# A change to a kernel

A Trainium2 kernel in raw Bass. Each change is traced through the code before it is run; then its result is given, and at the end why.

## The inputs

From the reference program:

~~~python
kernel_name = 'mk_flamingo_gated_d2_seqx_r8_19c38b'
~~~

The reference program's inputs, by name, type and shape:

~~~text
x: float32 [8, 128, 512]
ctx_4096: float32 [8, 128, 512]
mask_1x1xSxS2_ff0: float32 [1, 1, 128, 128]
g_xattn: float32 [2]
g_ffn: float32 [2]
L0_xattn_q_proj_w: float32 [4096, 512]
L0_xattn_k_proj_w: float32 [1024, 512]
L0_xattn_v_proj_w: float32 [1024, 512]
L0_xattn_o_proj_w: float32 [512, 4096]
L0_xattn_q_norm_w: float32 [128]
L0_xattn_k_norm_w: float32 [128]
L0_ffn_up: float32 [16, 32, 128]
L0_ffn_down: float32 [16, 128, 32]
L0_ffn_perm: int32 [512]
L1_xattn_Wt: float32 [128, 128]
L1_xattn_Wp: float32 [128, 128]
L1_xattn_Wg: float32 [128, 128]
L1_xattn_Wz: float32 [128, 16]
L1_xattn_gn_w: float32 [128]
L1_xattn_gn_b: float32 [128]
L1_ffn_gate_w: float32 [8, 512]
L1_ffn_gate_b: float32 [8]
L1_ffn_expert_w: float32 [8, 512, 512]
L1_ffn_expert_b: float32 [8, 512]
~~~

## The kernel

This version passes the check below. Parts that the changes do not touch are left out, as marked.

~~~python
from contextlib import ExitStack
import concourse.bass as bass
from concourse.bass import IndirectOffsetOnAxis
from concourse import mybir
F32 = mybir.dt.float32
F32R = mybir.dt.float32r
I32 = mybir.dt.int32
ALU = mybir.AluOpType
ACT = mybir.ActivationFunctionType
LN_EXP_SET = "natural_log_exp_and_others"
AX_X = mybir.AxisListType.X
P = 128
B = 8
# ... lines 14 to 17 left out
HG = 4
# ... lines 19 to 39 left out
def reached(eng, sem, value):
    if not (isinstance(value, int) and value <= 0):
        eng.wait_ge(sem, value)
# ... lines 43 to 46 left out
def newton_rsqrt(eng, sem, count, half, seed, tmp, out, three_halves):
    eng.tensor_tensor(tmp, seed, seed, ALU.mult).then_inc(sem, 1)
    eng.wait_ge(sem, count + 1)
    eng.tensor_tensor(tmp, tmp, half, ALU.mult).then_inc(sem, 1)
    eng.wait_ge(sem, count + 2)
    eng.tensor_tensor(tmp, three_halves[:, 0:tmp.shape[1]], tmp, ALU.subtract).then_inc(sem, 1)
    eng.wait_ge(sem, count + 3)
    return eng.tensor_tensor(out, seed, tmp, ALU.mult)
# ... lines 55 to 87 left out
def project_kv(nc, d, s, block):
    with ExitStack() as ctx:
# ... lines 90 to 125 left out
        v_copied = m.sem("v_copied")
# ... lines 127 to 142 left out
        def _(sp):
# ... lines 144 to 156 left out
            for i in range(NU):
# ... lines 158 to 167 left out
                else:
                    sp.wait_ge(v_copied, i - NK + 1)
# ... lines 170 to 182 left out
        def _(act):
# ... lines 184 to 192 left out
            for i in range(NU):
# ... lines 194 to 208 left out
                else:
# ... lines 210 to 213 left out
                    act.activation(v_st[:, i % 2, :], kv_ps[i % 3][:, :], ACT.Copy).then_inc(v_copied, 1)
# ... lines 215 to 308 left out
        def _(pe):
            for i in range(NU):
                w, b = divmod(i, B)
                if i >= 3:
                    if i - 3 < NK:
                        pe.wait_ge(k_scaled, i - 2)
                    else:
                        pe.wait_ge(v_copied, i - 2 - NK)
# ... lines 317 to 325 left out
                    last = pe.matmul(kv_ps[i % 3][:, :], ctx_hi[:, kt, tok], lo, start=False, stop=(kt == KT - 1))
                last.then_inc(kv_done, 1)
                if 2 <= i < NK + 2:
                    n = i - 2
                    if n == 0:
                        pe.wait_ge(small_ld, 16 * 5)
                    pe.wait_ge(k_scaled, n + 1)
                    reached(pe, kT_copied, n - 1)
                    for h in range(HG):
                        last = pe.transpose(kT_ps[n % 2][:, h * P:(h + 1) * P], k_sb[:, n % 2, h * P:(h + 1) * P],
                                            s.ident[:, :])
                    last.then_inc(kT_done, 1)
                if XT0 <= i < XT0 + B:
                    n = i - XT0
                    pe.wait_ge(xln_done, n + 1)
                    reached(pe, xT_lo_done, n - 1)
                    for kt in range(KT):
                        last = pe.transpose(xT_ps[n % 2][:, kt * P:(kt + 1) * P], xln[:, n % 2, kt * P:(kt + 1) * P],
                                            s.ident[:, :])
                    last.then_inc(xT_done, 1)
        s.kv_sems = m.sems
        s.first_ld, s.wo0_ld, s.kT_stored, s.gates_ready = first_ld, wo_ld, kT_stored, gates_ready
        s.kv_w_lo_done, s.kv_xT_lo_done, s.kT_copied, s.v_copied = w_lo_done, xT_lo_done, kT_copied, v_copied
def attention(nc, d, s, block):
    with ExitStack() as ctx:
        m = Mem(nc, ctx)
        wq_raw, wo_raw = s.w_raw[:, 0, :, :], s.w_raw[:, 1, :, :]
        odd_hi, odd_lo = s.at("odd_hi", [P, 2, KT, D], 80, F32R), s.at("odd_lo", [P, 2, KT, D], 96, F32R)
        mv, xln2 = s.mv, s.hid
        wq_hi, wo_hi = [[w[:, i, :, :] for w in (s.w_hi, odd_hi)] for i in range(2)]
        wq_lo, wo_lo = [[w[:, i, :, :] for w in (s.w_lo, odd_lo)] for i in range(2)]
        kT, v_raw, mask = s.kT, s.v_raw, s.mask
        v_hi = m.sb("v_hi", [P, 4, P], F32R)
        v_lo = m.sb("v_lo", [P, 4, P], F32R)
        sq = s.at("q_sq", [P, HG, HALF], 118)
        qT_sb = m.sb("qT_sb", [P, 2, HG, HALF])
        same = m.sb("same_row", [P, ROWS])
        picked = m.sb("picked", [P, HG * HB, ROWS])
        p_sb = m.sb("p_sb", [P, 2, D])
        pT_hi = m.sb("pT_hi", [P, D], F32R)
        pT_lo = m.sb("pT_lo", [P, D], F32R)
        oT_hi = m.sb("oT_hi", [P, D], F32R)
        oT_lo = m.sb("oT_lo", [P, D], F32R)
        ss = m.sb("q_ss", [P, 2, HG * HB])
        lnss = m.sb("q_lnss", [P, 2, HG * HB])
        seed = m.sb("q_seed", [P, 2, HG * HB])
        val = m.sb("q_val", [P, 2, HG * HB])
        tmp = m.sb("q_tmp", [P, 2, HG * HB])
        rstd = m.sb("q_rstd", [P, 2, HG * HB])
        nmax = m.sb("nmax", [P, 2, HG])
        psum_ = m.sb("prob_sum", [P, 2, HG])
        rsum = m.sb("rsum", [P, 2, HG])
        qeps = m.sb("qeps", [P, 1])
        three_halves = m.sb("three_halves_q", [P, HG * HB])
        qeps_set, three_halves_set = m.sem("qeps_set"), m.sem("three_halves_q_set")
        mT_done, mT_copied = m.sem("mT_done"), s.mT_copied
        wq_ld, wo_ld = m.sem("wq_ld"), m.sem("wo_ld")
        kT_ld = [m.sem(f"kT_ld{i}") for i in range(2)]
        v_ld = [m.sem(f"v_ld{i}") for i in range(2)]
        wq_hi_done, wo_hi_done = m.sem("wq_hi_done"), m.sem("wo_hi_done")
        wq_lo_done, wo_lo_done = m.sem("wq_lo_done"), m.sem("wo_lo_done")
        x_step, xval_done = m.sem("x1_step"), s.xval2_done
        xln_ln, xseed_done, xnewton, xrstd_done = s.xln2_ln, s.xseed2_done, s.xnewton2, s.xrstd2_done
        xln_done, xT_done, xT_copied = s.xln2_done, s.xT2_done, s.xT2_copied
        v_hi_done, v_lo_done = m.sem("v_hi_done"), m.sem("v_lo_done")
        q_done, squared = m.sem("q_done"), m.sem("q_squared")
        ss_done, same_done, picked_done = m.sem("ss_done"), m.sem("same_row_done"), m.sem("ss_picked")
        sumsq_done, ln_done, seed_done = m.sem("q_sumsq"), m.sem("q_ln"), m.sem("q_seeded")
        newton, rstd_done = m.sem("q_newton"), m.sem("q_rstd_done")
        half_done = m.sem("q_half_done")
        qT_copied = m.sem("qT_copied")
        s_done, masked, max_done = m.sem("s_done"), m.sem("masked"), m.sem("max_done")
        exp_done, rsum_done, p_done = m.sem("exp_done"), m.sem("rsum_done"), m.sem("p_done")
        pT_done, pT_hi_done, pT_lo_done = m.sem("pT_done"), m.sem("pT_hi_done"), m.sem("pT_lo_done")
        pv_done, oT_hi_done, oT_lo_done = m.sem("pv_done"), m.sem("oT_hi_done"), m.sem("oT_lo_done")
        o_done, acc_done = m.sem("o_done"), m.sem("acc_done")
        s.stage_sems = m.sems
        s.q_done, s.o_done, s.acc_done, s.pT_lo_done, s.oT_lo_done = q_done, o_done, acc_done, pT_lo_done, oT_lo_done
        xT_ps, z_ps = [s.ps[i] for i in (0, 1, 4, 5)], [s.ps[i] for i in (0, 3, 0, 1)]
        def after(u, b, g, last):
# ... lines 406 to 415 stand in the diff
            for b in range(2, B):
                step(-1, 1, b)
            for b in range(B):
                step(0, 0, b)
            with eng.Fori(0, (G - 4) // 2) as r:
                for b in range(B):
                    step(2 * r + 1, 1, b)
                for b in range(B):
                    step(2 * r + 2, 0, b)
            for g in range(G - 3, G):
                for b in range(B):
                    step(g, g % 2, b)
            for b in range(4):
                step(G, 0, b)
        LN2_LAST = {HB - 1: slice(0, HB), HB + 1: slice(HB, HB + 2), B - 1: slice(HB + 2, B)}
        C45 = LN2_LAST[HB + 1]
        def unit_of(b):
            return b // HB, b % HB, slice(b // HB * HALF, (b // HB + 1) * HALF)
        @block.sync
        def _(sp):
            def loads(g):
                def v_half(c):
                    reached(sp, v_hi_done, 8 * g - 4 + 4 * c)
                    reached(sp, v_lo_done, 8 * g - 4 + 4 * c)
                    sp.dma_start(v_raw[:, 4 * c:4 * c + 4, :], d.v_scr[g, :, 4 * c:4 * c + 4, :])\
                        .then_inc(v_ld[c], 16)
                def kT_half(c):
                    reached(sp, s_done, 8 * g - 4 + 4 * c)
                    sp.dma_start(kT[:, c * HALF:(c + 1) * HALF], d.kT_scr[g, :, c * HALF:(c + 1) * HALF])\
                        .then_inc(kT_ld[c], 16)
                reached(sp, wo_lo_done, 4 * g)
                sp.dma_start(wo_raw[:, :, :], d.wo[g, :, :, :]).then_inc(wo_ld, 16)
                if isinstance(g, int) and g == 1:
                    sp.dma_start(s.exp_b[:, :], d.exp_b).then_inc(s.exp_b_ld, 16)
                v_half(0)
                kT_half(0)
                if not (isinstance(g, int) and g == G - 1):
                    load_wq(g + 1)
                fill(g)
                v_half(1)
                kT_half(1)
            def load_wq(g):
                reached(sp, wq_lo_done, 4 * g - 4)
                sp.dma_start(wq_raw[:, :, :], d.wq[g, :, :, :]).then_inc(wq_ld, 16)
            def fill(e):
                sp.dma_start(d.sorted_x[e].rearrange("(p k) n -> p (k n)", p=P), d.empty).then_inc(s.filled, 16)
            sp.wait_ge(s.kv_w_lo_done, 5 * KT)
            load_wq(1)
            for q in range(2):
                sp.wait_ge(s.v_stored[q], 16 * B)
            loads(1)
            with sp.Fori(2, G - 1) as g:
                loads(g)
            loads(G - 1)
            for dst, src in ((s.gate_w[:, :, :], d.gate_w), (s.gate_b[:, :], d.gate_b), (s.eid[:, :], d.eid),
                             (s.rows_before[:, :], d.rows_before), (s.upto[:, :, :], d.upto), (s.base[:, :], d.base),
                             (s.extra_row[:, :], d.extra_row), (s.token[:, :], d.token), (s.fold[:, :], d.fold)):
                sp.dma_start(dst, src).then_inc(s.gate_ld, 16)
            fill(0)
            sp.wait_ge(s.exp_b_split, 2)
            sp.dma_start(d.exp_b2[0], s.exp_b_hi[:, :].bitcast(F32)).then_inc(s.exp_b_stored, 16)
            sp.dma_start(d.exp_b2[1], s.exp_b_lo[:, :].bitcast(F32)).then_inc(s.exp_b_stored, 16)
            sp.wait_ge(q_done, 8 * G - 8)
            sp.wait_ge(o_done, 8 * G - 8)
            sp.dma_start(s.ctx_nat[:, :, :], d.ctx).then_inc(s.ctx_nat_ld, 16)
        @block.scalar
        def _(act):
            act.wait_ge(s.first_ld[0], 48)
            act.wait_ge(s.wo0_ld, 16)
            act.wait_ge(qeps_set, 1)
            def oT_split(u, b, g, odd):
                act.wait_ge(pv_done, u + 1)
                reached(act, o_done, u)
                act.activation(oT_hi[:, :], oT_ps[:, :], ACT.Copy).then_inc(oT_hi_done, 1)
            def exps(u, b, g, odd):
                act.wait_ge(max_done, u + 1)
                for h in range(HG):
                    last = act.activation(p_sb[:, b % 2, h * P:(h + 1) * P], p_sb[:, b % 2, h * P:(h + 1) * P],
                                          ACT.Exp, bias=nmax[:, b % 2, h:h + 1],
                                          accum_out=psum_[:, b % 2, h:h + 1])
                last.then_inc(exp_done, 1)
            def qT_copy(u, b, g, odd):
                c, h, _ = unit_of(b)
                act.wait_ge(q_done, u + 1)
                reached(act, s_done, u - h - 4)
                act.activation(qT_sb[:, c, h, :], q_ps[b % 2][:, :], ACT.Copy).then_inc(qT_copied, 1)
            def square(u, b, g, odd):
                reached(act, ss_done, 2 * g + b // HG)
                act.activation(sq[:, b % HG, :], q_ps[b % 2][:, :], ACT.Square).then_inc(squared, 1)
            def pT_split(u, b, g, odd):
                act.wait_ge(pT_done, u + 1)
                reached(act, pv_done, u)
                act.activation(pT_hi[:, :], pT_ps[:, :], ACT.Copy).then_inc(pT_hi_done, 1)
            def wq_split(kt):
                def stage(u, b, g, odd):
                    if b or (isinstance(g, int) and g == 0):
                        return
                    act.wait_ge(wq_ld, 16 * g)
                    reached(act, q_done, 8 * g - 8)
                    act.activation(wq_hi[odd][:, kt, :], wq_raw[:, kt, :], ACT.Copy).then_inc(wq_hi_done, 1)
                return stage
            def wo_split(h):
                def stage(u, b, g, odd):
                    if b:
                        return
                    reached(act, wo_ld, 16 * g)
                    reached(act, o_done, 8 * g - 8)
                    act.activation(wo_hi[odd][:, h, :], wo_raw[:, h, :], ACT.Copy).then_inc(wo_hi_done, 1)
                return stage
            def v_split(u, b, g, odd):
                reached(act, v_ld[b // 4], 16 * g)
                reached(act, pv_done, u - 3)
                act.activation(v_hi[:, b % 4, :], v_raw[:, b, :], ACT.Copy).then_inc(v_hi_done, 1)
            def q_seed(u, b, g, odd):
                c, h, _ = unit_of(b)
                if h < HG - 1:
                    return
                act.wait_ge(sumsq_done, 2 * g + c + 1)
                reached(act, rstd_done, 2 * g + c - 1)
                act.activation(lnss[:, c, :], ss[:, c, :], ACT.Ln, bias=qeps[:, 0:1]).then_inc(ln_done, 1)
                act.wait_ge(ln_done, 2 * g + c + 1)
                act.activation(seed[:, c, :], lnss[:, c, :], ACT.Exp, scale=-0.5).then_inc(seed_done, 1)
            def split_bias(u, b, g, odd):
                if isinstance(g, int) and g == 0 and b == B - 2:
                    act.wait_ge(s.exp_b_ld, 16)
                    act.activation(s.exp_b_hi[:, :], s.exp_b[:, :], ACT.Copy).then_inc(s.exp_b_split, 1)
            def seed_ln2(u, b, g, odd):
                if after(u, b, g, HB - 1):
                    act.wait_ge(xval_done, 1)
                    act.activation(s.xtmp[:, 0:HB], s.xval[:, 0:HB], ACT.Ln, scale=2.0).then_inc(xln_ln, 1)
                    act.wait_ge(xln_ln, 1)
                    act.activation(s.xseed[:, 0:HB], s.xtmp[:, 0:HB], ACT.Exp, scale=-0.5).then_inc(xseed_done, 1)
            def seed_ln2_45(u, b, g, odd):
                if after(u, b, g, HB + 1):
                    act.wait_ge(xval_done, 2)
                    act.activation(s.xtmp[:, C45], s.xval[:, C45], ACT.Ln, scale=2.0).then_inc(xln_ln, 1)
                    act.wait_ge(xln_ln, 2)
                    act.activation(s.xseed[:, C45], s.xtmp[:, C45], ACT.Exp, scale=-0.5).then_inc(xseed_done, 1)
            def copy_xT4(u, b, g, odd):
                if after(u, b, g, HB + 1):
                    act.wait_ge(xT_done, HB + 1)
                    act.activation(s.xT2[:, :, HB * P:(HB + 1) * P], blocks(xT_ps[2][:, :]), ACT.Copy)\
                        .then_inc(xT_copied[1], 1)
            def copy_xT(u, b, g, odd):
                if after(u, b, g, HB - 1):
                    act.wait_ge(s.exp_b_stored, 32)
                    for n in (0, 1, 2):
                        act.wait_ge(xT_done, n + 1)
                        act.activation(s.xT2[:, :, n * P:(n + 1) * P], blocks(xT_ps[n][:, :]), ACT.Copy)\
                            .then_inc(xT_copied[1], 1)
            def copy_z(*bs):
                for n in bs:
                    act.wait_ge(s.z_done, n + 1)
                    act.activation(s.z[:, n, :], z_ps[n][:, :], ACT.Copy).then_inc(s.z_copied[1], 1)
            def copy_z01(u, b, g, odd):
                if after(u, b, g, B - 2):
                    copy_z(0, 1)
            def copy_z23(u, b, g, odd):
                if after(u, b, g, B - 1):
                    copy_z(2, 3)
            weights = [(wq_split(kt), 10 - kt) for kt in range(KT)] + [(wo_split(h), 4 - h) for h in range(HG)]
# ... lines 577 to 583 stand in the diff
                pool.wait_ge(v_hi_done, u + 1)
                pool.tensor_tensor(v_lo[:, b % 4, :], v_raw[:, b, :], v_hi[:, b % 4, :].bitcast(F32), ALU.subtract)\
                    .then_inc(v_lo_done, 1)
            def normalize(u, b, g, odd):
                pool.wait_ge(rsum_done, u + 1)
                pool.tensor_tensor(blocks(p_sb[:, b % 2, :]), blocks(p_sb[:, b % 2, :]),
                                   per_block(rsum[:, b % 2, :], P), ALU.mult).then_inc(p_done, 1)
            def wq_split(kt):
                def stage(u, b, g, odd):
                    if b or (isinstance(g, int) and g == 0):
                        return
                    pool.wait_ge(wq_hi_done, 4 * g - 3 + kt)
                    pool.tensor_tensor(wq_lo[odd][:, kt, :], wq_raw[:, kt, :], wq_hi[odd][:, kt, :].bitcast(F32),
                                       ALU.subtract).then_inc(wq_lo_done, 1)
                return stage
            def wo_split(h):
                def stage(u, b, g, odd):
                    if b:
                        return
                    pool.wait_ge(wo_hi_done, 4 * g + h + 1)
                    pool.tensor_tensor(wo_lo[odd][:, h, :], wo_raw[:, h, :], wo_hi[odd][:, h, :].bitcast(F32),
                                       ALU.subtract).then_inc(wo_lo_done, 1)
                return stage
            def q_rstd(u, b, g, odd):
                c, h, _ = unit_of(b)
                if h < HG - 1:
                    return
                pool.wait_ge(half_done, 2 * g + c + 1)
                pool.wait_ge(seed_done, 2 * g + c + 1)
                reached(pool, rstd_done, 2 * g + c)
                reached(pool, masked, u - 7)
                newton_rsqrt(pool, newton, 3 * (2 * g + c), val[:, c, :], seed[:, c, :], tmp[:, c, :],
                             rstd[:, c, :], three_halves).then_inc(rstd_done, 1)
            def normalise_x(n):
                pool.tensor_scalar(xln2[:, n, :], s.x[:, n, :], mv[:, n, 0:1], s.xrstd[:, n:n + 1],
                                   ALU.subtract, ALU.mult).then_inc(xln_done[0], 1)
            def rstd_ln2(u, b, g, odd):
                if after(u, b, g, HB - 1):
                    pool.wait_ge(xseed_done, 1)
                    newton_rsqrt(pool, xnewton, 0, s.xval[:, 0:HB], s.xseed[:, 0:HB], s.xtmp[:, 0:HB],
                                 s.xrstd[:, 0:HB], s.c15).then_inc(xrstd_done, 1)
                    pool.wait_ge(xrstd_done, 1)
                    pool.wait_ge(q_done, 8 * G - 8)
                    pool.wait_ge(o_done, 8 * G - 8)
                    for n in (0, 1):
                        normalise_x(n)
            def rstd_ln2_45(u, b, g, odd):
                if after(u, b, g, HB + 1):
                    pool.wait_ge(xseed_done, 2)
                    newton_rsqrt(pool, xnewton, 3, s.xval[:, C45], s.xseed[:, C45], s.xtmp[:, C45], s.xrstd[:, C45],
# ... lines 634 to 640 stand in the diff
            weights = [(wq_split(kt), 10 - kt) for kt in range(KT)] + [(wo_split(h), 4 - h) for h in range(HG)]
            run(pool, weights + [(q_rstd, 4), (v_split, 2), (normalize, 0)],
                [(v_split, 2), (normalize, 0), (q_rstd, 4), (rstd_ln2, -3), (rstd_ln2_45, -3)])
        @block.vector
        def _(dve):
            for i in range(2):
                dve.wait_ge(s.kT_stored[i], 16 * B)
            dve.wait_ge(s.first_ld[2], 48)
            dve.wait_ge(s.gates_ready, 1)
            dve.memset(qeps[:, :], P * EPS).then_inc(qeps_set, 1)
            dve.memset(s.ones[:, :], 1.0).then_inc(s.ones_set, 1)
            dve.memset(s.gate_c[:, :, :], 0.0).then_inc(s.ones_set, 1)
            dve.memset(s.zero[:, :], 0.0).then_inc(s.ones_set, 1)
            dve.wait_ge(s.ones_set, 3)
            dve.tensor_copy(s.ones_r[:, :], s.ones[:, :]).then_inc(s.ones_set, 1)
            for k in range(EXTRA):
                dve.memset(s.steps[:, k:k + 1], float(P * (k + 1))).then_inc(s.ones_set, 1)
            dve.tensor_reduce(same[:, :], s.ident[:, :].rearrange("p (q t) -> p t q", t=ROWS), axis=AX_X, op=ALU.add)\
                .then_inc(same_done, 1)
            dve.wait_ge(same_done, 1)
            dve.wait_ge(mT_done, 1)
            dve.tensor_copy(s.mT[:, :], oT_ps[:, 0:P]).then_inc(mT_copied, 1)
            def oT_split(u, b, g, odd):
                dve.wait_ge(oT_hi_done, u + 1)
                dve.tensor_tensor(oT_lo[:, :], oT_ps[:, :], oT_hi[:, :].bitcast(F32), ALU.subtract)\
                    .then_inc(oT_lo_done, 1)
            def mask_max(u, b, g, odd):
                c, bb, _ = unit_of(b)
                dve.wait_ge(s_done, u + 1)
                if bb == 0:
                    dve.wait_ge(rstd_done, 2 * g + c + 1)
                reached(dve, pT_done, u - 1)
                for h in range(HG):
                    cols = slice(h * P, (h + 1) * P)
                    last = dve.scalar_tensor_tensor(out=p_sb[:, b % 2, cols], in0=s_ps[:, cols],
                                                    scalar=rstd[:, c, h * HB + bb:h * HB + bb + 1], in1=mask[:, :],
                                                    op0=ALU.mult, op1=ALU.add)
                last.then_inc(masked, 1)
                dve.wait_ge(masked, u + 1)
                dve.tensor_reduce(nmax[:, b % 2, :], blocks(p_sb[:, b % 2, :]), axis=AX_X, op=ALU.max,
                                  negate=True).then_inc(max_done, 1)
            def pick_sums(u, b, g, odd):
                c, h, _ = unit_of(b)
                if h < HG - 1:
                    return
                half = 2 * g + c
                dve.wait_ge(ss_done, half + 1)
                reached(dve, sumsq_done, half)
                dve.tensor_tensor(picked[:, :, :], blocks(ss_ps[:, :], HG * HB),
                                  same[:, :].unsqueeze(1).to_broadcast([P, HG * HB, ROWS]), ALU.mult).then_inc(picked_done, 1)
                dve.wait_ge(picked_done, half + 1)
                reached(dve, ln_done, half - 1)
                dve.tensor_reduce(ss[:, c, :], picked[:, :, :], axis=AX_X, op=ALU.add).then_inc(sumsq_done, 1)
            def q_half(u, b, g, odd):
                c, h, _ = unit_of(b)
                if h < HG - 1:
                    return
                dve.wait_ge(sumsq_done, 2 * g + c + 1)
                reached(dve, rstd_done, 2 * g + c - 1)
                dve.tensor_scalar(val[:, c, :], ss[:, c, :], 0.5, 0.5 * P * EPS, ALU.mult, ALU.add).then_inc(half_done, 1)
            def p_recip(u, b, g, odd):
                dve.wait_ge(exp_done, u + 1)
                reached(dve, p_done, u - 1)
                dve.reciprocal(rsum[:, b % 2, :], psum_[:, b % 2, :]).then_inc(rsum_done, 1)
            def pT_split(u, b, g, odd):
                dve.wait_ge(pT_hi_done, u + 1)
                dve.tensor_tensor(pT_lo[:, :], pT_ps[:, :], pT_hi[:, :].bitcast(F32), ALU.subtract)\
                    .then_inc(pT_lo_done, 1)
            def accumulate(u, b, g, odd):
                dve.wait_ge(o_done, u + 1)
                reached(dve, acc_done, u)
                dve.scalar_tensor_tensor(out=s.x[:, b, :], in0=o_ps[b % 2][:, :], scalar=s.tgates[:, 0:1],
                                         in1=s.x[:, b, :], op0=ALU.mult, op1=ALU.add).then_inc(acc_done, 1)
            def x_stats(u, b, g, odd):
                if isinstance(g, int) and g == G - 1:
                    dve.wait_ge(acc_done, u + 1)
                    layernorm_stats(dve, s, b, x_step, 2 * b).then_inc(x_step, 1)
                    if b in LN2_LAST:
                        layernorm_var(dve, s, x_step, 2 * (b + 1), LN2_LAST[b]).then_inc(xval_done, 1)
            def split_bias(u, b, g, odd):
                if isinstance(g, int) and g == 0 and b == B - 1:
                    dve.wait_ge(s.exp_b_split, 1)
                    dve.tensor_tensor(s.exp_b_lo[:, :], s.exp_b[:, :], s.exp_b_hi[:, :].bitcast(F32), ALU.subtract)\
                        .then_inc(s.exp_b_split, 1)
            def copy_xT(u, b, g, odd):
                if after(u, b, g, HB - 1):
                    dve.wait_ge(s.exp_b_stored, 32)
                    for n in (3,):
                        dve.wait_ge(xT_done, n + 1)
                        dve.tensor_copy(s.xT2[:, :, n * P:(n + 1) * P], blocks(xT_ps[n][:, :])).then_inc(xT_copied[0], 1)
            def normalise_ln2(u, b, g, odd):
                if after(u, b, g, HB - 1):
                    dve.wait_ge(xrstd_done, 1)
                    dve.wait_ge(q_done, 8 * G - 8)
                    dve.wait_ge(o_done, 8 * G - 8)
                    for n in (2, 3):
                        dve.tensor_scalar(xln2[:, n, :], s.x[:, n, :], mv[:, n, 0:1], s.xrstd[:, n:n + 1],
                                          ALU.subtract, ALU.mult).then_inc(xln_done[1], 1)
            def normalise_ln2_45(u, b, g, odd):
                if after(u, b, g, HB + 1):
                    dve.wait_ge(xrstd_done, 2)
                    for n in (HB, HB + 1):
                        dve.tensor_scalar(xln2[:, n, :], s.x[:, n, :], mv[:, n, 0:1], s.xrstd[:, n:n + 1],
                                          ALU.subtract, ALU.mult).then_inc(xln_done[1], 1)
            def copy_xT5(u, b, g, odd):
                if after(u, b, g, HB + 1):
                    dve.wait_ge(xT_done, HB + 2)
                    dve.tensor_copy(s.xT2[:, :, (HB + 1) * P:(HB + 2) * P], blocks(xT_ps[3][:, :])).then_inc(xT_copied[0], 1)
# ... lines 749 to 755 stand in the diff
                c, bb, _ = unit_of(b)
                pe.wait_ge(qT_copied, u - bb + HG)
                if bb == 0:
                    reached(pe, kT_ld[c], 16 * g)
                reached(pe, masked, u)
                for h in range(HG):
                    last = pe.matmul(s_ps[:, h * P:(h + 1) * P], qT_sb[:, c, h, bb * P:(bb + 1) * P],
                                     kT[:, b * P:(b + 1) * P], start=True, stop=True)
# ... lines 764 to 769 stand in the diff
                for kt in range(KT):
                    if b == 0 and not (isinstance(g, int) and g == 0):
                        pe.wait_ge(wq_lo_done, 4 * g - 3 + kt)
                    hi, lo = wq_hi[odd][:, kt, head], wq_lo[odd][:, kt, head]
                    xh, xl = s.xT_hi[:, kt, toks], s.xT_lo[:, kt, toks]
                    pe.matmul(q_ps[b % 2][:, :], hi, xh, start=(kt == 0), stop=False)
                    pe.matmul(q_ps[b % 2][:, :], hi, xl, start=False, stop=False)
                    last = pe.matmul(q_ps[b % 2][:, :], lo, xh, start=False, stop=(kt == KT - 1))
                last.then_inc(q_done, 1)
            def sum_squares(u, b, g, odd):
                if b % HG < HG - 1:
                    return
                pe.wait_ge(squared, u + 1)
                pe.wait_ge(s.ones_set, 1)
                reached(pe, picked_done, 2 * g + b // HG)
                heads = sq.rearrange("p h (b q t) -> p h b q t", q=P // ROWS, t=ROWS)
                for q in range(P // ROWS):
                    last = pe.matmul(ss_ps[q * ROWS:(q + 1) * ROWS, :], s.ones[:, 0:ROWS], heads[:, :, :, q, :],
                                     start=True, stop=True)
                last.then_inc(ss_done, 1)
            def p_transpose(u, b, g, odd):
                pe.wait_ge(p_done, u + 1)
                reached(pe, pT_lo_done, u)
                for h in range(HG):
                    last = pe.transpose(pT_ps[:, h * P:(h + 1) * P], p_sb[:, b % 2, h * P:(h + 1) * P],
                                        s.ident[:, :])
                last.then_inc(pT_done, 1)
            def o_proj(u, b, g, odd):
                pe.wait_ge(oT_lo_done, u + 1)
                reached(pe, acc_done, u - 1)
                if after(u, b, g, B - 3):
                    pe.wait_ge(s.z_copied[1], 2)
                for h in range(HG):
                    if b == 0:
                        pe.wait_ge(wo_lo_done, 4 * g + h + 1)
                    oh, ol = oT_hi[:, h * P:(h + 1) * P], oT_lo[:, h * P:(h + 1) * P]
                    pe.matmul(o_ps[b % 2][:, :], oh, wo_hi[odd][:, h, :], start=(h == 0), stop=False)
                    pe.matmul(o_ps[b % 2][:, :], ol, wo_hi[odd][:, h, :], start=False, stop=False)
                    last = pe.matmul(o_ps[b % 2][:, :], oh, wo_lo[odd][:, h, :], start=False, stop=(h == HG - 1))
                last.then_inc(o_done, 1)
            def values(u, b, g, odd):
                pe.wait_ge(pT_lo_done, u + 1)
                pe.wait_ge(v_lo_done, u + 1)
                if isinstance(u, int) and u == 0:
                    pe.wait_ge(mT_copied, 1)
                reached(pe, oT_lo_done, u)
                pe.matmul(oT_ps[:, :], v_hi[:, b % 4, :], pT_hi[:, :], start=True, stop=False)
                pe.matmul(oT_ps[:, :], v_lo[:, b % 4, :], pT_hi[:, :], start=False, stop=False)
                pe.matmul(oT_ps[:, :], v_hi[:, b % 4, :], pT_lo[:, :], start=False, stop=True).then_inc(pv_done, 1)
            def transpose_x(u, b, g, odd):
                if after(u, b, g, HB - 1):
                    pe.wait_ge(s.z_copied[1], 1)
                    pe.wait_ge(squared, UNITS)
                    pe.wait_ge(qT_copied, UNITS)
                    pe.wait_ge(picked_done, UNITS // HG)
                    pe.wait_ge(masked, UNITS)
                    for n in range(HB):
                        pe.wait_ge(xln_done[n // 2], n % 2 + 1)
                        for kt in range(KT):
                            last = pe.transpose(xT_ps[n][:, kt * P:(kt + 1) * P], xln2[:, n, kt * P:(kt + 1) * P],
                                                s.ident[:, :])
                        last.then_inc(xT_done, 1)
            def transpose_x45(u, b, g, odd):
                if after(u, b, g, HB + 1):
                    pe.wait_ge(xT_copied[1], 3)
                    pe.wait_ge(xT_copied[0], 1)
                    for n in (HB, HB + 1):
                        pe.wait_ge(xln_done[1], n - 1)
                        for kt in range(KT):
                            last = pe.transpose(xT_ps[n - 2][:, kt * P:(kt + 1) * P], xln2[:, n, kt * P:(kt + 1) * P],
                                                s.ident[:, :])
                        last.then_inc(xT_done, 1)
            def z_product(n):
                pe.matmul(z_ps[n][:, :], s.mT[:, :], s.ctx_nat[:, n, :], start=True, stop=True).then_inc(s.z_done, 1)
            def z01(u, b, g, odd):
                if after(u, b, g, B - 2):
                    pe.wait_ge(s.ctx_nat_ld, 16)
                    pe.wait_ge(squared, UNITS)
                    pe.wait_ge(qT_copied, UNITS)
                    pe.wait_ge(acc_done, u - 2)
                    z_product(0)
                    z_product(1)
            def z2(u, b, g, odd):
                if after(u, b, g, B - 1):
                    pe.wait_ge(xT_copied[1], 1)
                    z_product(2)
            def z3(u, b, g, odd):
                if after(u, b, g, B - 1):
                    pe.wait_ge(xT_copied[1], 2)
                    z_product(3)
            pe.wait_ge(s.first_ld[1], 48)
            pe.wait_ge(s.kv_w_lo_done, 5 * KT)
            pe.wait_ge(s.kv_xT_lo_done, B)
# ... lines 863 to 869 stand in the diff
def middle(nc, d, s, block):
    with ExitStack() as ctx:
        m = Mem(nc, ctx)
        mv, xval, xseed, xtmp, xrstd = s.mv, s.xval, s.xseed, s.xtmp, s.xrstd
        xshift = m.sb("xshift3", [P, B])
        hid, xln2 = s.hid, s.hid
        xT, yU, xg, yT = s.xT2, s.yU, s.xg, s.yT
        mT = s.mT
        zbn = m.sb("zbn", [P, B, 6])
        xln3, negm, yvar, yu = (m.sb(n, [P, B]) for n in ("xln3_ln", "neg_mean3", "yvar", "yu"))
        dev = m.sb("dev", [P, B])
        ctx_res, xln, prod = s.ctx_res, s.xln3, s.prod
        row, att, yval = m.sb("att_row", [P, B]), m.sb("att", [P, B]), m.sb("yval", [P, B])
        yln, yseed, ytmp, yrstd = (m.sb(n, [P, B]) for n in ("yln", "yseed", "ytmp", "yrstd"))
        xval_done, xln_ln, xseed_done = s.xval2_done, s.xln2_ln, s.xseed2_done
        newton, xrstd_done = s.xnewton2, s.xrstd2_done
        xln_done, xT_done, xT_copied = s.xln2_done, s.xT2_done, s.xT2_copied
        ctx_nat_ld = s.ctx_nat_ld
        xT_stored = [m.sem(f"xT2_stored{c}") for c in range(3)]
        gathered = [m.sem(f"xg_gathered{n}") for n in range(3 * KT)]
        up_done, gelu_done, down_done = m.sem("up_done"), m.sem("gelu_done"), m.sem("down_done")
        yT_copied = m.sem("yT_copied")
        scattered = [m.sem(f"yT_scattered{c}") for c in range(3)]
        yU_ld = [m.sem(f"yU_ld{i}") for i in range(3)]
        z_done, z_copied = s.z_done, s.z_copied
        g_done, g_copied = m.sem("g_done"), m.sem("g_copied")
        zbn_done, zmv_done, gmean_done = m.sem("zbn_done"), m.sem("zmv_done"), m.sem("gmean_done")
        dev_step, gvar_done, gvar_copied = m.sem("dev_step"), m.sem("gvar_done"), m.sem("gvar_copied")
        col_step = m.sem("col_step")
        y_done, x_done, xval3_done = m.sem("y_done"), m.sem("x2_done"), m.sem("xval3_done")
        bn_done, mv_done = m.sem("bn3_done"), m.sem("mv3_done")
        xln3_ln, xseed3_done, xrstd3_done = m.sem("xln3_ln"), m.sem("xseed3_done"), m.sem("xrstd3_done")
        newton4, negm_done = m.sem("newton_y"), m.sem("neg_mean3_done")
        newton3, xshift3_done, xln3_done = m.sem("newton3"), m.sem("xshift3_done"), m.sem("xln3_done")
        p_done, row_done, att_done = m.sem("pp_done"), m.sem("row_done"), m.sem("att_done")
        att_step, yval_done = m.sem("att_step"), m.sem("yval_done")
        yln_done, yseed_done, yrstd_done = m.sem("yln_done"), m.sem("yseed_done"), m.sem("yrstd_done")
        res_done, ctx_scaled, centred = m.sem("res_done"), m.sem("ctx_scaled"), m.sem("centred")
        s.res_done, s.centred, s.row_done, s.p_done, s.att_done = res_done, centred, row_done, p_done, att_done
        s.g_copied3, s.yrstd_done, s.xln3_done = g_copied, yrstd_done, xln3_done
        xT_ps, z_ps = {6: s.ps[0], 7: s.ps[1]}, {4: s.ps[6], 5: s.ps[7], 6: s.ps[2], 7: s.ps[3]}
        up_ps = [s.pairs[i] for i in (3, 2, 1)]
        yT_ps, g_ps = s.ps[0:2], s.ps[6:8]
        y_ps, p_ps, sm_ps = [s.ps[i] for i in (0, 2, 3)], [s.ps[i] for i in (4, 5, 0, 2)], s.ps[1]
        att_ps = s.ps[6]
        PACKS = 3 * KT
        C67 = slice(HB + 2, B)
        def pack(k):
            if k < KT:
                return k, slice(0, HALF)
            q, jt = divmod(k - KT, KT)
            return jt, slice(HALF + q * QTOK, HALF + (q + 1) * QTOK)
        def hidden(k, j):
            if k < KT:
                return hid[:, 4 * (k % 2) + 2 * j:4 * (k % 2) + 2 * j + 2, :]
            return hid[:, 2 * (k % 4):2 * (k % 4) + 2, :].rearrange("p a (c n) -> p (a c) n", n=QTOK)[:, 2 * j:2 * j + 2, :]
        def hidden_free(k):
            return 0 if k < 2 else k - 1 if k < KT else (k - KT) // 2 + 3 if k < 2 * KT else k - 3
        @block.sync
        def _(sp):
            for pair in range(HB):
                c = (0, 0, 1, 2)[pair]
                by_act, by_dve = ((2, 0), (3, 1), (4, 2), (0, 4))[pair]
                reached(sp, xT_copied[1], by_act)
                reached(sp, xT_copied[0], by_dve)
                lo = THIRDS[c][0] * P
                tok = slice(pair * QTOK, (pair + 1) * QTOK)
                sp.dma_start(d.xT_scr[c][:, tok.start - lo:tok.stop - lo].rearrange("(k p) n -> p k n", p=P),
                             xT[:, :, tok]).then_inc(xT_stored[c], 16)
            for c, (lo, hi) in enumerate(THIRDS):
                sp.wait_ge(scattered[c], 16 * KT)
                sp.dma_start(yU[:, :, lo * P:hi * P], d.yT_scr[c].rearrange("(k p) n -> p k n", p=P))\
                    .then_inc(yU_ld[c], 16)
            for e in (6, 7):
                sp.dma_start(s.exp_w[:, e, :, :], d.exp_w[e]).then_inc(s.exp_ld[e // 2], 16)
            sp.wait_ge(y_done, B)
            for e in (4, 5, 0, 1, 2, 3):
                sp.dma_start(s.exp_w[:, e, :, :], d.exp_w[e]).then_inc(s.exp_ld[e // 2], 16)
        @block.scalar
        def _(act):
# ... lines 950 to 1065 left out
        def _(dve):
# ... lines 1067 to 1072 left out
            def copy_xT(b):
# ... lines 1074 to 1089 left out
            copy_xT(6)
            copy_xT(7)
# ... lines 1092 to 1252 left out
def experts(nc, d, s, block):
    with ExitStack() as ctx:
# ... lines 1255 to 1291 left out
        def run(stages):
            last = max(-ahead for _, ahead in stages)
            first = max(ahead for _, ahead in stages)
            for i in range(-first, TILES + last):
                for stage, ahead in stages:
                    if 0 <= i + ahead < TILES:
                        stage(i + ahead)
# ... lines 1299 to 1319 left out
        def _(act):
# ... lines 1321 to 1366 left out
            run([(normalise, 2), (split_x, 1), (split_next_w, 3)])
# ... lines 1368 to 1396 left out
        def _(dve):
# ... lines 1398 to 1538 left out
            run([(split_x, 1), (add_y, -1), (split_next_w, 2)])
        @block.tensor
        def _(pe):
# ... lines 1542 to 1627 left out
            run([(transpose_tile, 1), (multiply, 0)])
class Names:
    pass
def flamingo(nc, a, out):
# ... lines 1632 to 1660 left out
    with ExitStack() as ctx:
# ... lines 1662 to 1710 left out
        with ExitStack() as stage:
            with ExitStack() as weights:
                w = Mem(nc, weights)
# ... lines 1714 to 1716 left out
                block = stage.enter_context(nc.Block())
# ... lines 1718 to 1783 left out
~~~

## The check

Each version is built for the chip and then run in the instruction-level simulator with its race detector on. The run must end, and the outputs must be finite and agree with the reference within bounds. A version can fail by a data race, a semaphore race, a deadlock, NaN or inf, wrong values, a read of memory that it has not written, or a refusal by the build. The simulator fills memory that was never written with NaN and refuses most reads of bytes that still belong to an earlier tile.

## Change 1, to the kernel above

~~~diff
--- before.py
+++ after.py
@@ -406,10 +406,11 @@
             return isinstance(g, int) and g == G - 1 and b == last
         q_ps, o_ps = s.ps[0:2], s.ps[2:4]
         ss_ps, s_ps, pT_ps, oT_ps = s.ps[4], s.ps[5], s.ps[6], s.ps[7]
-        def run(eng, stages, last_stages):
+        def run(eng, stages, last_stages, second=()):
             def step(g, odd, b):
                 last = isinstance(g, int) and 8 * g + b >= UNITS - QAHEAD
-                for stage, ahead in last_stages if last else stages:
+                fill = second and isinstance(g, int) and 8 * g + b == 1
+                for stage, ahead in last_stages if last else second if fill else stages:
                     u = 8 * g + b + ahead
                     if not isinstance(u, int) or 0 <= u < UNITS:
                         stage(u, (b + ahead) % B, g + (b + ahead) // B, (odd + (b + ahead) // B) % 2)
@@ -577,7 +578,8 @@
             run(act, [(oT_split, -2), (qT_copy, 5), (square, 5)] + weights
                 + [(exps, 0), (q_seed, 4), (pT_split, -1), (v_split, 2), (split_bias, 0)],
                 [(oT_split, -2), (qT_copy, 5), (square, 5), (pT_split, -1), (v_split, 2), (exps, 0), (q_seed, 4), (copy_z01, 0),
-                 (copy_xT, -4), (copy_z23, -2), (seed_ln2, -3), (seed_ln2_45, -3), (copy_xT4, -4)])
+                 (copy_xT, -4), (copy_z23, -2), (seed_ln2, -3), (seed_ln2_45, -3), (copy_xT4, -4)],
+                [(qT_copy, 5), (square, 5)] + weights + [(pT_split, -1), (exps, 0), (v_split, 2)])
         @block.gpsimd
         def _(pool):
             def v_split(u, b, g, odd):
@@ -634,7 +636,7 @@
                                  s.c15).then_inc(xrstd_done, 1)
             pool.wait_ge(wq_ld, 16)
             pool.wait_ge(same_done, 1)
-            pool.wait_ge(squared, 1)
+            pool.wait_ge(squared, 2)
             nc.clear_and_free_semaphores(s.kv_sems)
             pool.memset(three_halves[:, :], 1.5).then_inc(three_halves_set, 1)
             pool.wait_ge(three_halves_set, 1)
@@ -749,7 +751,8 @@
             run(dve, [(oT_split, -2), (mask_max, 0), (pick_sums, 4), (q_half, 4), (p_recip, 0), (pT_split, -1),
                       (accumulate, -2), (x_stats, -2), (split_bias, 0)],
                 [(oT_split, -2), (mask_max, 0), (normalise_ln2, -4), (pT_split, -1), (pick_sums, 4), (q_half, 4),
-                 (p_recip, 0), (normalise_ln2_45, -3), (copy_xT5, -4), (accumulate, -2), (copy_xT, -4), (x_stats, -2)])
+                 (p_recip, 0), (normalise_ln2_45, -3), (copy_xT5, -4), (accumulate, -2), (copy_xT, -4), (x_stats, -2)],
+                [(mask_max, 0), (pT_split, -1), (p_recip, 0)])
         @block.tensor
         def _(pe):
             def scores(u, b, g, odd):
@@ -764,6 +767,8 @@
                 last.then_inc(s_done, 1)
             def q_proj(u, b, g, odd):
                 c, h, toks = unit_of(b)
+                if isinstance(u, int) and u == 1:
+                    pe.wait_ge(s.v_copied, 2 * B)
                 reached(pe, qT_copied, u - 1)
                 reached(pe, squared, u - 1)
                 head = slice(h * P, (h + 1) * P)
@@ -863,7 +868,7 @@
             pe.wait_ge(s.kT_copied, 2 * B)
             pe.wait_ge(s.mid_ld, 16 * 10)
             pe.matmul(oT_ps[:, 0:P], s.wt[:, :], s.wzT[:, :], start=True, stop=True).then_inc(mT_done, 1)
-            pe.wait_ge(s.v_copied, 2 * B)
+            pe.wait_ge(s.v_copied, 2 * B - 1)
             run(pe, [(scores, 0), (sum_squares, 4), (q_proj, 6), (p_transpose, -1), (o_proj, -2), (values, -1)],
                 [(scores, 0), (sum_squares, 4), (z01, 0), (p_transpose, -1), (z2, -1), (transpose_x45, -4), (o_proj, -2),
                  (transpose_x, -4), (values, -1), (z3, -1)])
~~~

### Trace

1. The hunks, in order.
 - `run` gains `second=()`. At the slot where `8 * g + b == 1` with an int `g`, it uses `second` in place of `stages`.
 - The ACT call gets a second list: `qT_copy`, `square`, weights, `pT_split`, `exps`, `v_split`. Buffers: p_sb, pT_ps (bank 6), pT_hi, v_hi, wq_hi.
 - Pool's wait before `clear_and_free_semaphores(s.kv_sems)` goes from squared 1 to squared 2.
 - The DVE call gets a second list: `mask_max`, `pT_split`, `p_recip`. Buffers: p_sb, s_ps (bank 5), pT_lo, rsum.
 - `q_proj` on PE waits v_copied 2B = 16 when u is the int 1.
 - The PE wait before `run` drops from v_copied 16 to 15. Banks: those of kv_ps, and q_ps = ps[0:2].

2. Selection in `run`. Does `second` strike anywhere but g=0, b=1? For g=-1 with b from 2 to 7, 8g+b runs from -6 to -1. For g=0 it is 0 to 7, so it matches once. Inside `Fori`, g is not an int, so `fill` is False. Pool and PE pass nothing, so `fill` is `()`, which is falsy. The conditional tests `last` first, and `second if fill else stages` comes only after that; slot 1 lies in the first group, far from the last slots, since the schedule has separate groups from G-3 on. The stage call that follows is unchanged. Closed.

3. ACT at slot 1: which stages vanish? KT is 4, as `4 * g - 3 + kt` counts.
 - `oT_split` at -2 gives u=-1, which the bounds test drops.
 - `q_seed` at 4 gives u=5. `unit_of(5)` gives h=1, and `if h < HG - 1: return` applies.
 - `split_bias` acts only at b == B-2 = 6.
 - What is kept: qT_copy(6), square(6), exps(1), pT_split(0), v_split(3), and the weights. Of the weights, wq_split(kt=3) at ahead 7 gives u=8, b=0, g=1 and really works. It is in the list, so wq_hi_done still gets its fourth increment of that group. The wo_split slots give u=5, 4, 3, 2, all with b nonzero.
 Nothing with an increment is lost.

4. DVE at slot 1. `oT_split`, `accumulate` and `x_stats` at -2 give u=-1 and are skipped. `pick_sums` and `q_half` at u=5 have h=1 and return. `split_bias` needs b=7. mask_max(1), pT_split(0) and p_recip(1) all remain. No count shifts.

5. Can the new order close a wait cycle? ACT now does pT_split(0) before exps(1), and DVE does pT_split(0) before p_recip(1).
 - ACT pT_split(0) waits pT_done 1. PE p_transpose(0) needs p_done 1. Pool normalize(0) needs rsum_done 1. DVE p_recip(0) needs exp_done 1. ACT exps(0) supplies it. Every link after p_transpose is a slot 0 item.
 - PE at slot 1 issues scores(1), q_proj(7), then p_transpose(0). scores(1) needs qT_copied 4 and masked 1, both met in slot 0 or earlier. q_proj(7) needs qT_copied 6 and squared 6. Unit 5 is copied at ACT slot 0, so these are met as well.
 - Pool slot 0 runs v_split(2) before normalize(0). It needs v_hi_done 3, from ACT slot 0.
 - DVE mask_max(1) needs s_done 2, from scores(1), which precedes p_transpose(0) on PE. Then DVE pT_split(0) needs pT_hi_done 1, from ACT pT_split(0). exps(1) needs max_done 2, already issued on DVE. p_recip(1) needs exp_done 2.
 - PE values(0) needs pT_lo_done 1, which DVE issues before it depends on exps(1).
 - Pool at slot 1 runs its wq split (wq_hi_done 4), then v_split(3) (v_hi_done 4, from the end of ACT slot 1), then normalize(1). Nothing in ACT slot 1 waits for those.
 The order is acyclic.

6. Does the swap uncover a buffer overwrite?
 - pT_hi and pT_lo: at u=1 ACT has `reached(act, pv_done, u)` = 1, and DVE follows pT_hi_done 2, which implies it.
 - pT_ps: p_transpose(1) waits pT_lo_done 1. The ACT and DVE reads of bank 6 are ordered by pT_hi_done, which suits the Trainium skill's PSUM page: two engines must not touch one bank × quadrant at once.
 - nmax and psum_ slot 1: mask_max(3) waits pT_done 2, which comes through p_done 2, rsum_done 2 and exp_done 2. exps(3) waits max_done 4, which also lies beyond p_recip(1), by that same chain.
 - rsum slot 1: p_recip(3) waits p_done 2.
 - p_sb slot 0: mask_max(2) waits pT_done 1.
 All are guarded by semaphores rather than by list position.

7. The relaxed start on PE. Which PE writes now fall between v_copied 15 and 16? `run` begins with step(-1,1,2): q_proj has ahead 6, so u=-8+2+6=0, while `scores`, `sum_squares` and the rest have negative u. q_proj(0) writes q_ps[0] = ps[0]. At b=3, u=1 is an int, so `pe.wait_ge(s.v_copied, 2 * B)` stands before its first matmul. Only q_proj(0) runs early.

8. Could q_proj(0) overwrite the bank of the last V unit? The counts of 2B for K and V give NK=16 and NU=32, so the last unit is i=31 in kv_ps[31 % 3] = kv_ps[1]. Unit 30 is in kv_ps[0], and its copy is the fifteenth v_copied. If kv_ps is ps[0:3], then ps[0] is free at 15 and ps[1] is freed at 16, exactly where the new wait sits. The line that defines kv_ps is left out. The printed lines show no clash, since a collision would need kv_ps[1] to be ps[0]. q_proj(0)'s inputs are covered by the earlier `kv_w_lo_done` and `kv_xT_lo_done` waits, and it writes PSUM only.

9. Clearing the kv semaphores. v_copied belongs to `m.sems` of project_kv, so a PE wait now stands inside `run`; can Pool clear it too soon? PE's wait precedes q_proj(1), which makes q_done 2. ACT qT_copy(1) waits q_done 2, and square(1) follows it and makes squared 2. Only `square` on ACT increments squared, so Pool's `pool.wait_ge(squared, 2)` implies PE passed the wait. The old value 1 would not have; the change moves both together. ACT's v_copied increments come earlier in its stream. SP's printed waits on v_copied precede its load_wq(1), which feeds Pool's wq_ld wait.

10. Does squared 2 deadlock Pool? ACT reaches square(1) at step(-1,1,4). Before it come only qT_copy(0), square(0) and qT_copy(1); the weights at b=3 and b=2 are no-ops or out of range, and wo_split(0) at b=4 stands after square(1). ss_done is compared with 0, and PE q_proj(1) compares qT_copied and squared with 0. None of these needs Pool. PE's 16th v_copied comes from ACT's earlier block. No cycle.

11. Weighing. The dropped stages are all no-ops at slot 1, the reordering is consistent between ACT and DVE, and the semaphore clear keeps a chain. The riskiest new access is q_proj(0) into ps[0] before the last V copy, closed by `v_copied, 2 * B - 1` for unit 30 and by the wait at u == 1 for unit 31. The bank map of kv_ps remains the residual doubt. The forecast is a pass.

Verdict before the run: it passes the check (chance of passing: 90 in 100).

### Result

The version passed the check. It also gave the right result on a Trainium2 chip.

## Why change 1 passed

A near version failed with a semaphore race:

~~~text
SemaphoreRace: Pool (I-2850) clears semaphore 153:v_copied from 16 to 0 and is not ordered after PE (I-4577)'s wait for it >= 16, which this update can make false again: on hardware the wait may pass before that, after it, or never.
~~~

From that version to this one:

~~~diff
--- before.py
+++ after.py
@@ -637,5 +637,5 @@
             pool.wait_ge(wq_ld, 16)
             pool.wait_ge(same_done, 1)
-            pool.wait_ge(squared, 1)
+            pool.wait_ge(squared, 2)
             nc.clear_and_free_semaphores(s.kv_sems)
             pool.memset(three_halves[:, :], 1.5).then_inc(three_halves_set, 1)
~~~

The riskiest place is `pe.wait_ge(s.v_copied, 2 * B)`, moved into `q_proj` at u == 1. v_copied belongs to the set that Pool resets with `nc.clear_and_free_semaphores(s.kv_sems)`, so the clear must come after that wait.

With B = 8 the wait asks for 16. The chain is: PE passes the wait, q_proj(1) brings q_done to 2, ACT's qT_copy(1) waits `q_done, u + 1` = 2, and square(1), next on ACT, brings squared to 2. `pool.wait_ge(squared, 2)` closes it.

The near version waited for squared 1. That shows only square(0), hence q_proj(0), which PE issues before the moved wait. Its message names this pair: Pool's clear of v_copied from 16 to 0, not ordered after PE's wait for >= 16. The one differing line is the Pool wait. In the kernel before the change, squared 1 was enough, because PE waited for 16 before `run`, ahead of q_proj(0).

The rule comes from the message: a clear must be ordered after every wait that it could make false.

The reordered slot 1 holds because the stages it drops do nothing there, and the semaphores order the rest.

The trace in hindsight. The forecast was right. Step 9 decided it: it built the chain from the moved wait through q_done 2 and squared 2 to the clear, and said that the old value 1 "would not have" implied it, which the near version's message confirms. Step 8 rested on a left-out line, the definition of `kv_ps`, as it said; its own count holds (31 % 3 = 1, 30 % 3 = 0, unit 30 being the fifteenth V unit). The pass shows no clash on the bank that q_proj(0) writes, and the chip run gave the right result, though neither prints the bank map. The pass also settles the deadlock questions of steps 5 and 10 for this build.

To carry over. When a semaphore wait is moved later on one engine, find the instruction elsewhere that clears that semaphore and check that the count it waits for can only be reached after the moved wait has passed.
